# A change to a kernel

A Trainium2 kernel in Tile for eight cores. Each change is traced through the code before it is run; then its result is given, and at the end why.

## The inputs

From the reference program:

~~~python
kernel_name = 'mk_conv_preact_d4_conv_nchw2048_r4_1588b6'
~~~

The reference program's inputs, by name, type and shape, before any split over the cores:

~~~text
x: bfloat16 [4, 512, 16, 32]
L0_conv_gate_w: bfloat16 [8, 512]
L0_conv_w1: bfloat16 [8, 1024, 512]
L0_conv_w2: bfloat16 [8, 512, 1024]
L0_conv_w3: bfloat16 [8, 1024, 512]
L1_conv_w3: bfloat16 [512, 1, 3]
L1_conv_w7: bfloat16 [512, 1, 7]
L1_conv_w15: bfloat16 [512, 1, 15]
L1_conv_w_mix: bfloat16 [32, 96]
L2_conv_w3: bfloat16 [512, 1, 3]
L2_conv_w7: bfloat16 [512, 1, 7]
L2_conv_w15: bfloat16 [512, 1, 15]
L2_conv_w_mix: bfloat16 [32, 96]
L3_conv_w3: bfloat16 [512, 1, 3]
L3_conv_w7: bfloat16 [512, 1, 7]
L3_conv_w15: bfloat16 [512, 1, 15]
L3_conv_w_mix: bfloat16 [32, 96]
~~~

## The kernel

This version passes the check below.

~~~python
import contextlib
import numpy as np
import concourse.bass as bass
from concourse import mybir
from concourse.libnrt import PhysicalAddress, get_dma_mask_from_physical, logical_to_physical_core_id
BF = mybir.dt.bfloat16
F32 = mybir.dt.float32
I32 = mybir.dt.int32
U32 = mybir.dt.uint32
ALU = mybir.AluOpType
ACT = mybir.ActivationFunctionType
AX = mybir.AxisListType
GROUPS = [list(range(8))]
NT = 2048
D = 512
F = 1024
W = 96
TL = 32
CAP = 640
LEAD = 128
HP = LEAD + CAP
TAPS = (3, 7, 15)
JB = (2, 3, 5)
JU = (6, 10, 18)
J4 = (8, 12, 20)
NN = 76
NH = 12
NTOK = 304
NWARM = 4
NW1 = 4
def input_shard_spec():
    return {}
def _consts():
    p = np.arange(128)
    cb = np.zeros((128, 512), np.float32)
    cb[:, 0:128] = np.eye(128)
    cb[:, 128:256] = (p[:, None] > p[None, :])
    cb[:, 256:384] = 1.0
    cb[:, 384:512] = p[None, :]
    cf = np.zeros((128, 193), np.float32)
    cf[80:, 136] = 1.0
    cf[:, 0:128] = (p[:, None] // 16 == p[None, :] // 16) / 16.0
    cf[:, 128:136] = np.arange(8)[None]
    cf[:, 137:193] = -(np.arange(8)[None, :] > np.arange(7)[:, None]).astype(np.float32).reshape(1, 56)
    return cb, cf
def kernel(tc, ins, outs, dbg=None):
    nc = tc.nc
    V, S, PE, GP, SY = nc.vector, nc.scalar, nc.tensor, nc.gpsimd, nc.sync
    xin = ins["x"][:, :, :, :].rearrange("b t h d -> (b t) (h d)")
    cbn, cfn = _consts()
    import ml_dtypes
    btab = nc.inline_tensor(cbn.astype(ml_dtypes.bfloat16), name="btab")
    ftab = nc.inline_tensor(cfn, name="ftab")
    import ml_dtypes
    hm = np.zeros((8, 128, NN), np.float32)
    hm[0::2, :, 0:NH] = 1e28
    htab = nc.inline_tensor(hm.reshape(8, 128 * NN).astype(ml_dtypes.bfloat16), name="htab")
    with contextlib.ExitStack() as es:
        cp = es.enter_context(tc.sbuf_pool(name="cp", bufs=1))
        wk = es.enter_context(tc.sbuf_pool(name="wk", bufs=2))
        ps = es.enter_context(tc.psum_pool(name="ps", bufs=2))
        pid_s = SY.partition_id()
        pid_v = V.partition_id()
        ET = mybir.EngineType
        es.enter_context(tc.manual_schedule(engines={ET.PE, ET.Activation, ET.DVE, ET.Pool, ET.SP}))
        def evac(eng, out, in_):
            (S.copy if eng == "S" else V.tensor_copy)(out=out, in_=in_)
        x_own = cp.tile([128, 3, D], BF, name="x_own")
        SY.dma_start(x_own[:, 1:3, :], xin[bass.ds(pid_s * 256, 256), :].rearrange("(b p) d -> p b d", p=128))
        perm = cp.tile([128, 128], BF, name="perm")
        cb = cp.tile([128, 512], BF, name="cb")
        S.dma_start(cb[:], btab[:, :])
        cf = cp.tile([128, 193], F32, name="cf")
        S.dma_start(cf[:], ftab[:, :])
        gate = cp.tile([8, D], BF, name="gate")
        SY.dma_start(gate[:], ins["L0_conv_gate_w"][:, :])
        ident, tri, ones, iot = (cb[:, 128 * i:128 * i + 128] for i in range(4))
        gsum = cf[:, 0:128]
        iota8 = cf[:, 128:136]
        junk = cp.tile([128, 512], BF, name="junk")
        V.memset(junk[:], 0.0)
        xc = [cp.tile([128, HP], BF, name=f"xc{c}", tag=("Sel", "xd", "sq", "T12")[c]) for c in range(4)]
        for c in range(4):
            V.memset(xc[c][:].bitcast(F32), 0.0)
        mhalf = cp.tile([128, 4], F32, name="mhalf")
        V.memset(mhalf[:], -0.5)
        mine = cp.tile([128, 8], F32, name="mine")
        V.memset(mine[:], 0.0)
        V.memset(mine[:, bass.ds(pid_v, 1)], 1.0)
        onesn = cp.tile([128, 128], BF, name="onesn")
        GP.memset(onesn[:], 1.0 / 8192.0)
        epst = cp.tile([128, 1], F32, name="epst")
        GP.memset(epst[:], 1e-5)
        actw = wk.tile([128, 1], F32, name="actw")
        S.activation(out=actw[:], in_=mhalf[:, 0:1], func=ACT.Silu)
        w1r = cp.tile([128, 8, D], BF, name="w1r", tag="rawA")
        w32r = cp.tile([128, 2, 4096], BF, name="w32r", tag="rawBC")
        w3r = w32r[:, 0].rearrange("p (b d) -> p b d", b=8)
        w2r = w32r[:, 1].rearrange("p (b f) -> p b f", b=4)
        for w_, nm in ((w1r[:], "L0_conv_w1"), (w3r, "L0_conv_w3")):
            for h in range(2):
                SY.dma_start(w_[:, 4 * h:4 * h + 4, :], ins[nm][bass.ds(pid_s, 1), 512 * h:512 * h + 512, :].rearrange("o (b p) d -> p (o b) d", p=128))
        SY.dma_start(x_own[:, 0, :], xin[bass.ds((pid_s * 256 + (NT - 128)) % NT, 128), :])
        wmix = cp.tile([32, 3, 96], BF, name="wmix")
        traw = cp.tile([128, 3, 100], BF, name="traw")
        ROFF = (0, 12, 40)
        SOFF = (0, 24, 64)
        for l in range(3):
            SY.dma_start(wmix[:, l, :], ins[f"L{l+1}_conv_w_mix"][:, :])
            for s, k in enumerate(TAPS):
                SY.dma_start(traw[:, l, ROFF[s]:ROFF[s] + 4 * k].rearrange("p (h k) -> p h k", k=k), ins[f"L{l+1}_conv_w{k}"][:, :, :].rearrange("(h p) o k -> p h (o k)", p=128))
        def late_loads():
            SY.dma_start(hold[:], xs[1][0:1, 1, 7, :])
            SY.dma_start(w2r, ins["L0_conv_w2"][bass.ds(pid_s, 1), :, :].rearrange("o (b p) f -> p (o b) f", p=128))
            SY.dma_start(hbig[:], htab[bass.ds(pid_s, 1), :].rearrange("o (p f) -> (o p) f", p=128))
        hold = cp.tile([1, W], BF, name="hold")
        hbig = cp.tile([128, NN], BF, name="hbig")
        xs = [cp.tile([128, 2, 8, W], BF, name=f"xs{z}", tag=f"xs{z}") for z in range(2)]
        xr = [cp.tile([128, 2, 8, W], BF, name=f"xr{z}", tag=f"xr{z}") for z in range(2)]
        cnts = cp.tile([128, 8], BF, name="cnts")
        cnta = cp.tile([128, 8, 8], BF, name="cnta")
        ccx = tc.collective(replica_groups=GROUPS, shared_outs=[xr[0][:], xr[1][:], cnta[:]], sems=5)
        cc = ccx.__enter__()
        RP = cp.tile([128, 4, 3, 136], BF, name="RP")
        GP.memset(RP[:], 0.0)
        Ts = {}
        TAGS = {(1, 0): "w3T", (1, 1): "w2T", (2, 0): "xs0", (2, 1): "w1T", (2, 2): "rawBC"}
        def t_alloc(l, s, eng=GP):
            T = Ts[l, s] = cp.tile([128, 16, J4[s], 32], BF, name=f"T{l}{s}", tag=TAGS.get((l, s), f"T{l}{s}"))
            eng.memset(T[:, :, 0:2, :], 0.0)
        def warm(n, w=512):
            wup = ps.tile([128, 512], F32, name="wup", tag="Y")
            for _ in range(n):
                PE.matmul(wup[:, 0:w], lhsT=junk[:, 0:128], rhs=junk[:, 0:w], start=True, stop=True)
        for a in range(4):
            V.tensor_copy(out=perm[:, 32 * a:32 * a + 32], in_=cb[:, 32 * (3 - a):32 * (3 - a) + 32])
        warm(8)
        t_alloc(0, 2)
        gT = cp.tile([128, 4, 8], BF, name="gT")
        sg = cp.tile([128, 8], F32, name="sg")
        mrn = cp.tile([128, 3, 3], F32, name="mrn")
        Mk = cp.tile([128, 3, 8], BF, name="Mk")
        Wg = cp.tile([128, 3, 8], F32, name="Wg")
        def gating(bs, first):
            n = len(bs)
            sl_ = slice(bs[0], bs[0] + n)
            def t(name, shape, dt=F32):
                return wk.tile([128, n] + shape, dt, name=f"{name}{n}", bufs=1)
            xtp = ps.tile([128, 8, 128], BF, name="xtp", tag="Y")
            for i, b in enumerate(bs):
                for c in range(4):
                    PE.transpose(xtp[:, i * 4 + c, :], x_own[:, b, 128 * c:128 * c + 128], ident)
            xT = wk.tile([128, 8, 128], BF, name="xT", bufs=1)
            me = t("me", [2])
            if first:
                gtp = ps.tile([128, 4, 8], BF, name="gtp", tag="sm")
                for c in range(4):
                    PE.transpose(gtp[:, c, :], gate[:, 128 * c:128 * c + 128], ident[0:8, 0:8])
                scr = wk.tile([128, D], BF, name="scr", bufs=1)
                S.activation(out=scr[:], in_=x_own[:, 2, :], func=ACT.Copy, scale=1.0 / D, accum_out=me[:, 1, 0:1])
                S.activation(out=scr[:], in_=x_own[:, 2, :], func=ACT.Square, scale=D ** -0.5, accum_out=me[:, 1, 1:2])
            for i in range(n):
                S.copy(out=xT[:, 4 * i:4 * i + 4, :], in_=xtp[:, 4 * i:4 * i + 4, :])
            st6 = t("st6", [6])
            mv = t("mv", [2])
            V.bn_stats(out=st6[:, 0, :], in_=x_own[:, bs[0], :])
            V.bn_aggr(out=mv[:, 0, :], in_=st6[:, 0, :])
            V.tensor_copy(out=me[:, 0:1, 0], in_=mv[:, 0:1, 0])
            V.tensor_tensor(out=me[:, 0:1, 1], in0=mv[:, 0:1, 0], in1=mv[:, 0:1, 0], op=ALU.mult)
            V.tensor_tensor(out=me[:, 0:1, 1], in0=me[:, 0:1, 1], in1=mv[:, 0:1, 1], op=ALU.add)
            if first:
                V.tensor_copy(out=gT[:], in_=gtp[:])
            yield
            gps = ps.tile([128, 2 * n], F32, name="gps", tag="sm")
            PE.matmul(gps[:], lhsT=gsum, rhs=me[:].rearrange("p b k -> p (b k)"), start=True, stop=True)
            gm = t("gm", [2])
            V.tensor_copy(out=gm[:].rearrange("p b k -> p (b k)"), in_=gps[:])
            var = t("var", [])
            V.tensor_tensor(out=var[:], in0=gm[:, :, 0], in1=gm[:, :, 0], op=ALU.mult)
            V.tensor_scalar(out=mrn[:, sl_, 0], in0=gm[:, :, 0], scalar1=-1.0, scalar2=None, op0=ALU.mult)
            V.scalar_tensor_tensor(out=var[:], in0=gm[:, :, 1], scalar=1e-5, in1=var[:], op0=ALU.add, op1=ALU.subtract)
            GP.tensor_tensor(out=mrn[:, sl_, 1], in0=var[:], in1=mhalf[:, 0:n], op=ALU.pow)
            if not first:
                yield
            else:
                GP.tensor_tensor(out=mrn[:, sl_, 2], in0=mrn[:, sl_, 0], in1=mrn[:, sl_, 1], op=ALU.mult)
                sgp = ps.tile([128, 8], F32, name="sgp", tag="sm")
                for c in range(4):
                    PE.matmul(sgp[:], lhsT=ones, rhs=gT[:, c, :], start=(c == 0), stop=(c == 3))
                V.tensor_copy(out=sg[:], in_=sgp[:])
                wpiece(w1r, w1T, 0, 0, "S")
            lg = ps.tile([128, 3, 8], F32, name="lg", tag="sm")
            for i in range(n):
                for c in range(4):
                    PE.matmul(lg[:, i, :], lhsT=xT[:, i * 4 + c, :], rhs=gT[:, c, :], start=(c == 0), stop=(c == 3))
            m8 = t("m8", [8])
            ix = t("ix", [8], U32)
            lc = t("lc", [8])
            for i, b in enumerate(bs):
                V.scalar_tensor_tensor(out=lc[:, i, :], in0=sg[:], scalar=mrn[:, b, 0:1], in1=lg[:, i, :], op0=ALU.mult, op1=ALU.add)
            for i, b in enumerate(bs):
                V.max(out=m8[:, i, :], in_=lc[:, i, :])
            for i, b in enumerate(bs):
                V.max_index(out=ix[:, i, :], in_max=m8[:, i, :], in_values=lc[:, i, :])
            yield
            tk = t("tk", [2, 8])
            V.tensor_tensor(out=tk[:], in0=iota8.unsqueeze(1).unsqueeze(1).broadcast_to([128, n, 2, 8]), in1=ix[:, :, 0:2].unsqueeze(3).broadcast_to([128, n, 2, 8]), op=ALU.is_equal)
            V.tensor_tensor(out=Mk[:, sl_, :], in0=tk[:, :, 0, :], in1=tk[:, :, 1, :], op=ALU.add)
            yield
            if not first:
                V.tensor_tensor(out=mrn[:, sl_, 2], in0=mrn[:, sl_, 0], in1=mrn[:, sl_, 1], op=ALU.mult)
            yield
            dd = t("dd", [])
            V.tensor_tensor(out=dd[:], in0=m8[:, :, 0], in1=m8[:, :, 1], op=ALU.subtract)
            V.tensor_tensor(out=dd[:], in0=dd[:], in1=mrn[:, sl_, 1], op=ALU.mult)
            yield
            th = t("th", [])
            S.activation(out=th[:], in_=dd[:], func=ACT.Tanh, scale=0.5)
            yield
            gw = t("gw", [2])
            for k in range(2):
                V.tensor_scalar(out=gw[:, :, k], in0=th[:], scalar1=0.5 - k, scalar2=0.5, op0=ALU.mult, op1=ALU.add)
            V.tensor_tensor(out=tk[:], in0=tk[:], in1=gw[:].unsqueeze(3).broadcast_to([128, n, 2, 8]), op=ALU.mult)
            V.tensor_tensor(out=Wg[:, sl_, :], in0=tk[:, :, 0, :], in1=tk[:, :, 1, :], op=ALU.add)
            yield
        w1T = cp.tile([128, 4, F], BF, name="w1T", tag="w1T")
        w3T = cp.tile([128, 4, F], BF, name="w3T", tag="w3T")
        w2T = cp.tile([128, 8, D], BF, name="w2T", tag="w2T")
        def wpiece(wr, wT, h, c2, eng):
            tp = ps.tile([128, 2, 512], BF, name="tpw", tag="A", bufs=4)
            for c in range(2):
                for j in range(4):
                    PE.transpose(tp[:, c, 128 * j:128 * j + 128], wr[:, 4 * h + j, 128 * (2 * c2 + c):128 * (2 * c2 + c) + 128], ident)
            if eng is None:
                return tp
            evac(eng, wT[:, 2 * c2:2 * c2 + 2, 512 * h:512 * h + 512], tp[:])
        def w2piece(i, eng):
            tp = ps.tile([128, 1024], BF, name="tpw2", tag="Y")
            for f in range(2):
                for db in range(4):
                    PE.transpose(tp[:, 512 * f + 128 * db:512 * f + 128 * db + 128], w2r[:, db, 128 * (2 * i + f):128 * (2 * i + f) + 128], ident)
            evac(eng, w2T[:, 2 * i:2 * i + 2, :].rearrange("p f d -> p (f d)"), tp[:])
        G0 = gating([1, 2], True)
        next(G0)
        next(G0)
        xn0 = cp.tile([128, 2, D], BF, name="xn0")
        for b in range(2):
            GP.tensor_scalar(out=xn0[:, b, :], in0=x_own[:, 1 + b, :], scalar1=mrn[:, 1 + b, 1:2], scalar2=mrn[:, 1 + b, 2:3], op0=ALU.mult, op1=ALU.add)
        wpiece(w1r, w1T, 0, 1, "S")
        wpiece(w1r, w1T, 1, 0, "S")
        next(G0)
        SC = ps.tile([128, 3, 8], F32, name="SC", tag="sm")
        PE.matmul(SC[:, 1:3, :], lhsT=tri, rhs=Mk[:, 1:3, :], start=True, stop=False, skip_group_check=True)
        PE.matmul(SC[:, 1, :], lhsT=ones, rhs=Mk[:, 2, :], start=False, stop=True, skip_group_check=True)
        cntp = ps.tile([128, 8], F32, name="cntp", tag="sm")
        for b in (1, 2):
            PE.matmul(cntp[:], lhsT=ones, rhs=Mk[:, b, :], start=(b == 1), stop=(b == 2))
        cnt0 = cp.tile([128, 8], F32, name="cnt0")
        S.activation(out=cnt0[:], in_=cntp[:], func=ACT.Copy, bias=0.5)
        wpiece(w1r, w1T, 1, 1, "S")
        sla = wk.tile([128, 2, 8], F32, name="sla", bufs=1)
        V.tensor_scalar(out=sla[:], in0=Mk[:, 1:3, :], scalar1=1000.0, scalar2=float(W - 1 - 1000), op0=ALU.mult, op1=ALU.add)
        next(G0)
        sl2 = wk.tile([128, 16, 2], BF, name="sl2", bufs=1)
        V.tensor_tensor(out=sl2[:], in0=sla[:].rearrange("p b e -> p (b e)").unsqueeze(2).broadcast_to([128, 16, 2]), in1=SC[:, 1:3, :].rearrange("p b e -> p (b e)").unsqueeze(2).broadcast_to([128, 16, 2]), op=ALU.subtract)
        P = cp.tile([128, 2, 8, W], BF, name="P", tag="P")
        for b in range(2):
            V.tensor_tensor(out=P[:, b].rearrange("p e (x y) -> p e x y", y=2),
                            in0=iot[:, 0:W].rearrange("p (x y) -> p x y", y=2).unsqueeze(1).broadcast_to([128, 8, W // 2, 2]),
                            in1=sl2[:, 8 * b:8 * b + 8, :].unsqueeze(2).broadcast_to([128, 8, W // 2, 2]), op=ALU.is_equal)
        V.tensor_scalar(out=cnts[:], in0=cnt0[:], scalar1=float(1 << 24), scalar2=float(1 << 24), op0=ALU.add, op1=ALU.subtract)
        inc_c = cc.remote_dma_broadcast_einops(cnta[:], cnts[:], remote_sem=cc.sems[4], repeat="R p f -> S p R f")
        if True:
            incs = []
            for c in range(4):
                z, ci = c // 2, c % 2
                dps = [ps.tile([128, 4 * W], F32, name="dp", **(dict(tag="A", bufs=4) if ci else dict(tag="Y"))) for _ in range(2)]
                for b in range(2):
                    for eh in range(2):
                        PE.matmul(dps[eh][:], lhsT=xn0[:, b, 128 * c:128 * c + 128], rhs=P[:, b, 4 * eh:4 * eh + 4, :].rearrange("p e w -> p (e w)"), start=(b == 0), stop=(b == 1))
                for eh in range(2):
                    evac("SV"[eh], xs[z][:, ci, 4 * eh:4 * eh + 4, :], dps[eh][:].rearrange("p (e w) -> p e w", w=W))
                incs.append(cc.remote_dma_broadcast_einops(xr[z][:, ci], xs[z][:, ci], remote_sem=cc.sems[c], rearrange="R P S F -> S P R F"))
            cc.wait_inc(cc.sems[4], inc_c, acquire=[cnta[:]])
            for c in range(4):
                cc.wait_inc(cc.sems[c], incs[c], acquire=[xr[c // 2][:, c % 2]])
        ccx.__exit__(None, None, None)
        sfx = wk.tile([128, 7, 8], F32, name="sfx", bufs=1)
        V.scalar_tensor_tensor(out=sfx[:], in0=cnta[:, :, bass.ds(pid_v, 1)].rearrange("p s o -> p o s").broadcast_to([128, 7, 8]), scalar=float(W),
                               in1=cf[:, 137:193].rearrange("p (d s) -> p d s", d=7), op0=ALU.min, op1=ALU.mult)
        sfr = wk.tile([128, 7], F32, name="sfr", bufs=1)
        V.tensor_reduce(out=sfr[:], in_=sfx[:], axis=AX.X, op=ALU.add)
        qi = cp.tile([128, 7], I32, name="qi")
        V.tensor_scalar(out=qi[:], in0=sfr[:], scalar1=float(HP - 128), scalar2=0.0, op0=ALU.add, op1=ALU.max)
        late_loads()
        for b in range(4):
            for s, K in enumerate(TAPS):
                GP.tensor_copy(out=RP[:, b, :, SOFF[s]:SOFF[s] + 4 * JU[s]].rearrange("p l (h u) -> p l h u", u=JU[s])[:, :, :, b:b + K],
                               in_=traw[:, :, ROFF[s]:ROFF[s] + 4 * K].rearrange("p l (h k) -> p l h k", k=K))
        for h in range(2):
            for c2 in range(2):
                tpl = wpiece(w3r, w3T, h, c2, "SVSS"[2 * h + c2])
        _, qv = nc.values_load_multi_w_load_instructions(qi[0:1, :], engines=(ET.DVE, ET.PE), min_val=0, max_val=HP - 128, skip_runtime_bounds_check_because="qi is clamped at 0 and is HP - 128 less a sum of counts")
        def close_up(c, d):
            V.tensor_copy(out=xc[c][:, 32:HP][:, bass.ds(qv[d], W)] if d < 7 else xc[c][:, HP - W:HP], in_=xr[c // 2][:, c % 2, d, :])
        steps = [[(0, r), (1, r)] for r in range(4)] + [[(0, r), (1, r), (2, r - 4)] for r in range(4, 8)] + [[(2, r), (3, r - 4)] for r in range(4, 8)] + [[(3, r)] for r in range(4, 8)]
        for i, row in enumerate(steps):
            for c, r in row:
                close_up(c, 7 - r)
        wsel = cp.tile([128, 4, 408, 2], BF, name="wsel")
        def taps(h4):
            tp = ps.tile([128, 512], F32, name="tapp", tag="Y")
            for b in range(4):
                PE.matmul(tp[32 * b:32 * b + 32, 0:408], lhsT=ident[:, 32 * h4:32 * h4 + 32], rhs=RP[:, b].rearrange("p l n -> p (l n)"), start=True, stop=True, skip_group_check=True)
            S.copy(out=wsel[:, h4], in_=tp[:, 0:408].unsqueeze(2).broadcast_to([128, 408, 2]))
        wmT = cp.tile([128, 3, 3, 32], BF, name="wmT")
        mp = ps.tile([128, 9, 32], F32, name="mp", tag="sm")
        for i in range(9):
            for b in range(4):
                PE.matmul(mp[32 * b:32 * b + 32, i, :], lhsT=wmix[:, i // 3, 32 * (i % 3):32 * (i % 3) + 32], rhs=ident[0:32, 0:32], start=(i == 0), stop=(i == 8), skip_group_check=True)
        S.copy(out=wmT[:].rearrange("p l i c -> p (l i) c"), in_=mp[:])
        warm(NW1)
        G1 = gating([0], False)
        next(G1)
        rel = cp.tile([128, 3, 8], F32, name="rel")
        late = cp.tile([128, 3, 8], BF, name="late")
        lred = cp.tile([128, 1], F32, name="lred")
        full = cp.tile([128, 1], I32, name="full")
        yr2 = cp.tile([128, 4096], BF, name="yr2", tag="rawA")
        ys2 = cp.tile([128, 4096], BF, name="ys2", tag="w1T")
        YC = ((0, 256), (256, 128), (384, 128))
        ZC = ((0, 0), (0, 1), (1, 0), (2, 0))
        yr, ys = ([t_[:, 8 * c0:8 * (c0 + cw)].rearrange("p (e c) -> p e c", e=8) for c0, cw in YC] for t_ in (yr2, ys2))
        Sel = cp.tile([128, 8, 4, NN], BF, name="Sel", tag="Sel")
        sTb = {1: cp.tile([128, 8, 128], BF, name="sT1", tag="P"), 2: cp.tile([128, 8, 128], BF, name="sT2", tag="xs1"), 0: cp.tile([128, 8, 128], BF, name="sT0")}
        def sel_build(b, e4):
            for e in range(e4 * 4, e4 * 4 + 4):
                V.tensor_scalar(out=sTb[b][:, e, :], in0=iot, scalar1=rel[:, b, e:e + 1], scalar2=Wg[:, b, e:e + 1], op0=ALU.is_equal, op1=ALU.mult)
        def sel_piece(b, e4, eng):
            tp = ps.tile([128, 4, 128], BF, name="tp", tag="A", bufs=4)
            for k in range(4):
                PE.transpose(tp[:, k, :], sTb[b][:, e4 * 4 + k, :], ident)
            n0, n1, t0 = (0, NH, 80) if b == 0 else (NH + 32 * (b - 1), NH + 32 * b, 0)
            evac(eng, Sel[:, e4 * 4:e4 * 4 + 4, :, n0:n1], tp[:, :, t0:].rearrange("p e (n a) -> p e a n", a=4))
        t_alloc(0, 1)
        t_alloc(0, 0)
        cch = tc.collective(replica_groups=GROUPS, shared_outs=[yr2[:]], sems=3)
        ccy = cch.__enter__()
        def t_chunks(l, eng, s, hs=range(16)):
            if (l, s) not in Ts:
                t_alloc(l, s, eng)
            T = Ts[l, s]
            for h in hs:
                r = (16 * s + h) % 3
                o0 = l * 136 + SOFF[s] + (h // 4) * JU[s]
                eng.tensor_tensor(out=T[:, h, 2:, :].rearrange("p u (x y) -> p u x y", y=2),
                                  in0=wsel[:, h % 4, o0:o0 + JU[s], :].unsqueeze(2).broadcast_to([128, JU[s], 16, 2]),
                                  in1=wmT[:, l, r, :].rearrange("p (x y) -> p x y", y=2).unsqueeze(1).broadcast_to([128, JU[s], 16, 2]), op=ALU.mult)
                yield 0.05 + 0.0176 * JU[s]
        def all_chunks(lst):
            for l, s in lst:
                yield from t_chunks(l, V, s)
        chunks = all_chunks([(0, 2), (0, 1), (0, 0), (1, 2)])
        def fill(us):
            while us > 0:
                c = next(chunks, None)
                if c is None:
                    return
                us -= c
        hT = cp.tile([128, 8, HP], BF, name="hT", tag="hT")
        HC = CAP // 2
        SB = [(1, 0), (1, 1), (2, 0), (2, 1), (0, 0), (0, 1)]
        def extra(i):
            if i == 2:
                next(G1)
                for k in (2, 3):
                    list(t_chunks(2, GP, 0, range(k, 16, 4)))
            if i == 3:
                next(G1)
            if i == 4:
                next(G1)
                next(G1)
                V.tensor_scalar(out=Mk[:, 0, :], in0=Mk[:, 0, :], scalar1=cf[:, 136:137], scalar2=None, op0=ALU.mult)
                next(G0)
                next(G1)
            if i == 5:
                next(G0)
                next(G1)
            if i == 6:
                PE.matmul(SC[:, 0, :], lhsT=tri, rhs=Mk[:, 0, :], start=True, stop=True, skip_group_check=True)
                V.tensor_scalar(out=rel[:], in0=SC[:], scalar1=-1.0, scalar2=float(TL + W - 1), op0=ALU.mult, op1=ALU.add)
                V.tensor_tensor(out=rel[:, 0, :], in0=rel[:, 0, :], in1=cnts[:], op=ALU.subtract)
                next(G0)
            if i == 7:
                next(G1)
                V.tensor_scalar(out=late[:, 0, :], in0=rel[:, 0, :], scalar1=0.0, scalar2=None, op0=ALU.is_lt)
                V.tensor_scalar(out=late[:, 1:3, :], in0=rel[:, 1:3, :], scalar1=float(TL), scalar2=None, op0=ALU.is_lt)
                V.tensor_tensor(out=late[:], in0=late[:], in1=Mk[:], op=ALU.mult)
            if i == 14:
                lsum = ps.tile([128, 24], F32, name="lsum", tag="sm")
                PE.matmul(lsum[:], lhsT=ones, rhs=late[:].rearrange("p b e -> p (b e)"), start=True, stop=True)
                tot = wk.tile([128, 8], F32, name="tot", bufs=1)
                V.tensor_reduce(out=tot[:], in_=cnta[:].rearrange("p s e -> p e s"), axis=AX.X, op=ALU.add)
                lall = wk.tile([128, 32], F32, name="lall", bufs=1)
                V.tensor_scalar(out=lall[:, 24:32], in0=tot[:], scalar1=float(CAP), scalar2=None, op0=ALU.is_gt)
                V.tensor_copy(out=lall[:, 0:24], in_=lsum[:])
                V.tensor_reduce(out=lred[:], in_=lall[:], axis=AX.X, op=ALU.add)
                V.tensor_copy(out=full[:], in_=lred[:])
            if i < 2:
                taps(i + 2)
            if 4 <= i < 8:
                w2piece(i - 4, "S")
            if 8 <= i < 14:
                sel_build(*SB[i - 8])
            if i == 4:
                list(t_chunks(2, GP, 2))
            if 2 <= i < 8:
                fill(0.5)
        def up(pp, f, hh, c, i):
            PE.matmul(pp[i][:], lhsT=(w1T, w3T)[i][:, c, 128 * f:128 * f + 128], rhs=xc[c][:, LEAD + HC * hh:LEAD + HC * hh + HC], start=(c == 0), stop=(c == 3))
        ahead = [[ps.tile([128, HC], F32, name=f"pp{i}", tag="A", bufs=4) for i in range(2)] for _ in range(2)]
        for c in range(4):
            for hh in range(2):
                for i in range(2):
                    up(ahead[hh], 0, hh, c, i)
            if c < 2:
                taps(c)
                list(t_chunks(2, GP, 0, range(c, 16, 4)))
        for f in range(8):
            for hh in range(2):
                pp = ahead[hh] if f == 0 else [ps.tile([128, HC], F32, name=f"pp{i}", tag="A", bufs=4) for i in range(2)]
                if f:
                    for i in range(2):
                        for c in range(4):
                            up(pp, f, hh, c, i)
                sl = wk.tile([128, HC], BF, name="sl", bufs=3)
                S.activation(out=sl[:], in_=pp[0][:], func=ACT.Silu)
                V.tensor_tensor(out=hT[:, f, LEAD + hh * HC:LEAD + hh * HC + HC], in0=sl[:], in1=pp[1][:], op=ALU.mult)
                extra(2 * f + hh)
        if True:
            cc = ccy
            incs = []
            yT = [cp.tile([128, 2, HP], BF, name=f"yT{i}", tag=f"xr{i}") for i in range(2)]
            for i in range(2):
                V.memset(yT[i][:, :, 0:LEAD], 0.0)
            def to_slots(c, engs):
                z, ci = ZC[c]
                n = 8 // len(engs)
                for i, eng in enumerate(engs):
                    tp = ps.tile([128, n, 128], BF, name="tpy", tag="Y")
                    for d in range(n * i, n * i + n):
                        PE.transpose(tp[:, d - n * i, :], yT[c // 2][:, c % 2, bass.ds(qv[d], 128) if d < 7 else slice(HP - 128, HP)], ident)
                    evac(eng, ys[z][:, n * i:n * i + n, 128 * ci:128 * ci + 128], tp[:])
            def yexchange(z):
                incs.append(cc.remote_dma_broadcast_einops(yr[z], ys[z], remote_sem=cc.sems[z], rearrange="R P S F -> S P R F"))
            for c in range(4):
                for hh in range(2):
                    yp = ps.tile([128, HC], F32, name="yp", tag="A", bufs=4)
                    for f in range(8):
                        PE.matmul(yp[:], lhsT=w2T[:, f, 128 * c:128 * c + 128], rhs=hT[:, f, LEAD + HC * hh:LEAD + HC * hh + HC], start=(f == 0), stop=(f == 7))
                    evac("S", yT[c // 2][:, c % 2, LEAD + HC * hh:LEAD + HC * hh + HC], yp[:])
                    if hh == 0 and c:
                        to_slots(c - 1, "SV")
                        if c == 1:
                            t_alloc(1, 2, V)
                        if c == 2:
                            t10 = t_chunks(1, GP, 0)
                        if c > 1:
                            yexchange(c - 2)
                            for _ in range(4):
                                next(t10)
                    if c == 2 and hh == 0:
                        over = nc.values_load(full[0:1, 0:1], engines=(ET.PE, ET.Activation, ET.DVE, ET.SP, ET.Pool), min_val=0, max_val=1 << 20)
                    if 2 * c + hh < 6:
                        sel_piece(*SB[2 * c + hh], "S")
                    fill(1.3 if c < 2 else 1.0 if hh == 0 and c == 2 else 0.6)
        identp = ident.rearrange("p (n a) -> p a n", a=4)
        cpts = [ps.tile([128, NTOK], F32, name="cpt", tag="A", bufs=4) for _ in range(4)]
        def own_rows(c):
            cp3 = cpts[c][:].rearrange("p (a n) -> p a n", a=4)
            cc_ = slice(128 * c, 128 * c + 128)
            PE.matmul(cp3[:, :, 0:NH], lhsT=x_own[:, 0, cc_], rhs=identp[:, :, 20:32], start=True, stop=False, skip_group_check=True)
            for b in range(2):
                PE.matmul(cp3[:, :, NH + 32 * b:NH + 32 * b + 32], lhsT=x_own[:, 1 + b, cc_], rhs=identp, start=False, stop=False, skip_group_check=True)
        def expert_rows(c):
            z, ci = ZC[c]
            for e in range(8):
                PE.matmul(cpts[c][:], lhsT=yr[z][:, e, 128 * ci:128 * ci + 128], rhs=Sel[:, e].rearrange("p a n -> p (a n)"), start=False, stop=(e == 7), skip_group_check=True)
        xd = cp.tile([128, 4, 384], BF, name="xd", tag="xd")
        acc = cp.tile([128, 3, D], F32, name="acc", tag="w2T")
        fb = cp.tile([128, 12, 512], BF, name="fb", tag="hT")
        wge = cp.tile([128, 3, 1], F32, name="wge")
        with tc.If(over != 0, preferred_fallthrough_block=False):
            for b in range(3):
                V.tensor_scalar(out=fb[:, 0, :], in0=x_own[:, b, :], scalar1=mrn[:, b, 1:2], scalar2=mrn[:, b, 2:3], op0=ALU.mult, op1=ALU.add)
                tp = ps.tile([128, 4, 128], BF, name="tpd", tag="Y")
                for c in range(4):
                    PE.transpose(tp[:, c, :], fb[:, 0, 128 * c:128 * c + 128], ident)
                S.copy(out=xd[:, :, 128 * b:128 * b + 128], in_=tp[:])
                V.tensor_copy(out=acc[:, b, :], in_=x_own[:, b, :])
            with tc.For_i(0, 8, 1) as e:
                V.tensor_copy(out=wge[:], in_=Wg[:, :, bass.ds(e, 1)])
                with tc.For_i(0, F, 128) as f:
                    raw = fb[:, 0:3, :]
                    wt = fb[:, 6:9, :]
                    SY.dma_start(raw[:, 0, :], ins["L0_conv_w1"][bass.ds(e, 1), bass.ds(f, 128), :].rearrange("o f d -> (o f) d"))
                    SY.dma_start(raw[:, 1, :], ins["L0_conv_w3"][bass.ds(e, 1), bass.ds(f, 128), :].rearrange("o f d -> (o f) d"))
                    SY.dma_start(raw[:, 2, :].rearrange("p (b f) -> p b f", b=4), ins["L0_conv_w2"][bass.ds(e, 1), :, bass.ds(f, 128)].rearrange("o (b p) f -> p (o b) f", p=128))
                    for k in range(3):
                        tp = ps.tile([128, 4, 128], BF, name="tpd", tag="Y")
                        for c in range(4):
                            PE.transpose(tp[:, c, :], raw[:, k, 128 * c:128 * c + 128], ident)
                        evac("SVS"[k], wt[:, k, :], tp[:].rearrange("p c f -> p (c f)"))
                    pp = [ps.tile([128, 384], F32, name=f"ppd{k}", tag="sm") for k in range(2)]
                    for k in range(2):
                        for c in range(4):
                            PE.matmul(pp[k][:], lhsT=wt[:, k, 128 * c:128 * c + 128], rhs=xd[:, c, :], start=(c == 0), stop=(c == 3))
                    S.activation(out=fb[:, 9, 0:384], in_=pp[0][:], func=ACT.Silu)
                    V.tensor_tensor(out=fb[:, 10, 0:384], in0=fb[:, 9, 0:384], in1=pp[1][:], op=ALU.mult)
                    for b in range(3):
                        yb = ps.tile([128, 512], F32, name="yb", tag="Y")
                        PE.matmul(yb[:], lhsT=fb[:, 10, 128 * b:128 * b + 128], rhs=wt[:, 2, :], start=True, stop=True)
                        V.scalar_tensor_tensor(out=acc[:, b, :], in0=yb[:], scalar=wge[:, b, :], in1=acc[:, b, :], op0=ALU.mult, op1=ALU.add)
            for b in range(3):
                V.tensor_copy(out=x_own[:, b, :], in_=acc[:, b, :])
            V.memset(Sel[:], 0.0)
        to_slots(3, "SV")
        yexchange(2)
        for c in range(4):
            own_rows(c)
        for z in range(3):
            cc.wait_inc(cc.sems[z], incs[z], acquire=[yr[z]])
        cch.__exit__(None, None, None)
        expert_rows(0)
        expert_rows(1)
        fill(1.0)
        list(t10)
        t11 = t_chunks(1, GP, 1, range(12))
        t11v = t_chunks(1, V, 1, range(12, 16))
        for _ in range(2):
            next(t11)
        S.activation(out=actw[:], in_=epst[:], func=ACT.Sqrt)
        cv5 = cp.tile([128, 4, 16, NN], BF, name="cv5", tag="hT")
        xb = cp.tile([128, 16, NN], BF, name="xb0", tag="P")
        sq = cp.tile([128, 16, NN], BF, name="sq", tag="sq")[:]
        def stat_tiles():
            return [ps.tile([128, NN], F32, name=f"stp{k}", tag=("sm", "Y")[k]) for k in range(2)]
        stp = stat_tiles()
        def square(xb, h0, h1, n0):
            S.activation(out=sq[:, h0:h1, n0:], in_=xb[:, h0:h1, n0:], func=ACT.Square)
        def stats(stp, xb, heads, n0, first, last):
            for k, src in ((0, xb), (1, sq)):
                for i, h in enumerate(heads):
                    PE.matmul(stp[k][:, n0:], lhsT=onesn[:], rhs=src[:, h, n0:], start=(first and k == 0 and i == 0), stop=(last and i == len(heads) - 1), skip_group_check=True)
        def halo_stats(stp, n0):
            PE.matmul(stp[1][:, n0:NN], lhsT=ones, rhs=hbig[:, n0:], start=True, stop=False, skip_group_check=True)
        xnat = cp.tile([128, 4, 4, NN], BF, name="xnat", tag="xr1")
        sqn = sq.rearrange("p (c a) n -> p c a n", a=4)
        def relayout(c, pieces, c0=None):
            c0 = c if c0 is None else c0
            for i in pieces:
                q, hh = 3 - i // 4, i % 4
                (GP.tensor_copy if c == 3 and i > 11 else S.copy if (c == 2 and i > 11) or (c == 3 and i < 10) else V.tensor_copy)(out=xb[32 * q:32 * q + 32, 4 * c0 + hh:4 * c + 4:4, :], in_=xnat[32 * hh:32 * hh + 32, c0:c + 1, 3 - q, :])
        def nstats(c):
            for k, src in ((0, xnat), (1, sqn)):
                for a in range(4):
                    PE.matmul(stp[k][:], lhsT=onesn[:], rhs=src[:, c, a, :], start=(k == 0 and c == 0 and a == 0), stop=(c == 3 and a == 3), skip_group_check=True)
        halo_stats(stp, 0)
        for c in range(4):
            if c > 1:
                expert_rows(c)
            evac("VVSS"[c], xnat[:, c].rearrange("p a n -> p (a n)"), cpts[c][:])
            S.activation(out=sqn[:, c].rearrange("p a n -> p (a n)"), in_=cpts[c][:], func=ACT.Square)
            if c == 1:
                relayout(1, range(16), 0)
            if c == 2:
                relayout(2, range(16))
            if c > 1:
                nstats(c - 2)
        nstats(2)
        nstats(3)
        relayout(3, (10, 11, 12, 13, 14, 15, 0, 1, 2, 3))
        list(t11)
        if dbg is not None:
            SY.dma_start(dbg["x1"][:, :], xb[:].rearrange("p h n -> p (h n)"))
        def warm2():
            wt = ps.tile([128, 512], F32, name="wt", tag="Y")
            for _ in range(NWARM):
                PE.matmul(wt[:], lhsT=ident, rhs=cb[:], start=True, stop=True)
        warm2()
        for l in range(3):
            n0 = 4 * l
            nw = NN - n0
            ng = 19 - l
            red = wk.tile([128, 2, 19], F32, name="red")
            for k in range(2):
                V.tensor_reduce(out=red[:, k, l:], in_=stp[k][:, n0:].rearrange("p (g f) -> p g f", f=4), axis=AX.X, op=ALU.add)
            m2 = wk.tile([128, 19], F32, name="m2")
            S.activation(out=m2[:, l:], in_=red[:, 0, l:], func=ACT.Square)
            vv = wk.tile([128, 19], F32, name="vv")
            V.scalar_tensor_tensor(out=vv[:, l:], in0=red[:, 1, l:], scalar=1e-5, in1=m2[:, l:], op0=ALU.add, op1=ALU.subtract)
            rn = wk.tile([128, 19], F32, name="rn")
            re = wk.tile([128, 2, 19, 4], BF, name="re")
            S.copy(out=re[:, 1, l:, :], in_=red[:, 0, l:].unsqueeze(2).broadcast_to([128, ng, 4]))
            V.reciprocal(out=rn[:, l:], in_=vv[:, l:])
            if l == 0:
                relayout(3, range(4, 7))
            S.activation(out=re[:, 0, l:, :], in_=rn[:, l:].unsqueeze(2).broadcast_to([128, ng, 4]), func=ACT.Sqrt)
            if l == 0:
                relayout(3, range(7, 10))
            ref = re[:].rearrange("p k g f -> p k (g f)")
            xn = cv5[:, 2 + l % 2]
            def center(g):
                hs = slice(4 * g, 4 * g + 4)
                V.tensor_tensor(out=xn[:, hs, n0:], in0=xb[:, hs, n0:], in1=ref[:, 1, n0:].unsqueeze(1).broadcast_to([128, 4, nw]), op=ALU.subtract)
            def scale(g):
                hs = slice(4 * g, 4 * g + 4)
                V.tensor_tensor(out=xn[:, hs, n0:], in0=xn[:, hs, n0:], in1=ref[:, 0, n0:].unsqueeze(1).broadcast_to([128, 4, nw]), op=ALU.mult)
            GO = ((0, 1, 2, 3), (1, 2, 3, 0), (3, 0, 1, 2))[l]
            center(GO[0])
            scale(GO[0])
            center(GO[1])
            center(GO[2])
            scale(GO[1])
            scale(GO[2])
            center(GO[3])
            scale(GO[3])
            n1 = n0 + 4
            if l < 2:
                xb2 = cv5[:, l]
                stp = stat_tiles()
                halo_stats(stp, n1)
            else:
                xb2 = cp.tile([128, 16, NN], BF, name="xb3", tag="xr0")[:]
                of = outs[0][:, :, :, :].rearrange("b t h d -> (b t) (h d)").rearrange("(s n a) c -> n s a c", s=8, a=4)
                PIECE = ((0, 0, 64), (8, 0, 64))
                fo = [cp.tile([w, 4, 8, 32], BF, name=f"fo{i}", tag=("Sel", "xs1", "xr1")[i]) for i, (h, c, w) in enumerate(PIECE)]
                fin = [cp.tile([PIECE[i][2], 8, 1024], BF, name=f"fin{i}", tag=tag) for i, tag in enumerate(("T01", "w3T"))]
                cco = es.enter_context(tc.collective(replica_groups=GROUPS, shared_outs=[t_[:] for t_ in fin], sems=2))
                def to_tokens(i, h0, nh, c0, w, eng, tag):
                    tp = ps.tile([w, 4, 128], F32, name="tpo", tag=tag)
                    for k in range(nh):
                        PE.matmul(tp[:, k, :], lhsT=xb2[:, h0 + k, NH + c0:NH + c0 + w], rhs=perm[:], start=(k == 0), stop=(k == nh - 1), skip_group_check=True)
                    evac(eng, fo[i][:, :, h0 % 8:h0 % 8 + nh, :], tp[:, 0:nh].rearrange("p h (a d) -> p a h d", a=4))
                def send(i):
                    for arm in tc.SwitchCoreId([ET.Pool], n=256):
                        me = arm.logical % 8
                        phys = [logical_to_physical_core_id(arm.logical - me + r, arm.node_id_4) for r in range(8)]
                        masks = [get_dma_mask_from_physical(p, phys[0]) for p in phys]
                        to = PhysicalAddress.from_phys(phys[0], node_id=arm.node_id_4)
                        if me:
                            cco.remote_dma(fin[i][:, me, :], fo[i][:].rearrange("p a h d -> p (a h d)"), remote_sem=cco.sems[i], pid=to.pnc, routing_id=to.rid, dma_engine_mask=masks[me])
                        else:
                            cco.wait_entry_barrier(synchronizes=[fin[i][:, 1:, :]])
                            cco.wait_inc(cco.sems[i], sum(bin(m).count("1") for m in masks[1:]), acquire=[fin[i][:, 1:, :]])
            def conv(cv, h0, nh, c0, w, res, mid):
                first = True
                for hh in range(nh):
                    if hh == nh // 2:
                        mid()
                    h = h0 + hh
                    o = cv[:, hh, c0:c0 + w]
                    if res:
                        PE.matmul(o, lhsT=ident, rhs=xb[:, h, c0:c0 + w], start=first, stop=False, skip_group_check=True)
                        first = False
                    for i3 in range(3):
                        i_ = 3 * h + i3
                        s, hs = i_ // 16, i_ % 16
                        J = JB[s]
                        Th = Ts[l, s][:, hs, :, :].rearrange("p u d -> p (u d)")
                        for j in range(J):
                            jj = J - 1 - j
                            rhs = xn[:, hs, c0 - j:c0 + w - j]
                            PE.matmul(o, lhsT=Th[:, 128 * jj:128 * jj + 128], rhs=rhs, start=first, stop=(hh == nh - 1 and i3 == 2 and jj == 0), skip_group_check=True)
                            first = False
            def add(cv, h0, nh, c0, w):
                V.tensor_tensor(out=xb2[:, h0:h0 + nh, c0:c0 + w], in0=cv[:, :, c0:c0 + w], in1=xb[:, h0:h0 + nh, c0:c0 + w], op=ALU.add)
            if l == 2:
                SEG = ((0, 4, 4, 0, 64), (0, 0, 4, 0, 64), (1, 12, 4, 0, 64), (1, 8, 2, 0, 64), (1, 10, 2, 0, 64))
                def mid_of(k):
                    def mid():
                        if 1 <= k < 3:
                            to_tokens(*SEG[k - 1], "S", ("Y", "sm")[k % 2])
                            if k == 2:
                                send(0)
                        if k == 4:
                            to_tokens(*SEG[2], "S", "sm")
                    return mid
                for k, (i, h0, nh, c0, w) in enumerate(SEG):
                    cv = ps.tile([128, nh, NN], F32, name="cv", tag="A", bufs=4)
                    conv(cv, h0, nh, NH + c0, w, False, mid_of(k))
                    add(cv, h0, nh, NH + c0, w)
                to_tokens(*SEG[3], "V", "Y")
                to_tokens(*SEG[4], "S", "sm")
                send(1)
                break
            HG = ((12, 4), (8, 4), (4, 4), (2, 2), (0, 2)) if l else ((0, 4), (4, 4), (8, 4), (12, 2), (14, 2))
            pe_res = ((4,), (3, 4))[l]
            for g, (h0, nh) in enumerate(HG):
                cv = ps.tile([128, nh, NN], F32, name="cv", tag="A", bufs=4)
                conv(cv, h0, nh, n1, NN - n1, g in pe_res, lambda: None)
                if g in pe_res:
                    S.copy(out=xb2[:, h0:h0 + nh, n1:], in_=cv[:, :, n1:])
                    S.activation(out=sq[:, h0:h0 + nh, n1:], in_=cv[:, :, n1:], func=ACT.Square)
                else:
                    add(cv, h0, nh, n1, NN - n1)
                    if l == 0:
                        fill(0.9)
                        next(t11v)
                    square(xb2, h0, h0 + nh, n1)
                if True:
                    for gps_ in {1: ((0,),), 2: ((1,),), 4: ((2, 3), (4,))}.get(g, ()):
                        stats(stp, xb2, [h for gp in gps_ for h in range(HG[gp][0], sum(HG[gp]))], n1, gps_ == (0,), gps_ == (4,))
            if l == 0:
                fill(99)
                list(t_chunks(2, GP, 1))
            warm2()
            xb = xb2
        def own(eng, i):
            h, c, w = PIECE[i]
            eng.dma_start(of[c:c + w, 0, :, 32 * h:32 * h + 256], fo[i][:].rearrange("p a h d -> p a (h d)"))
        def others(eng, i, a):
            h, c, w = PIECE[i]
            eng.dma_start(of[c:c + w, 1:, a, 32 * h:32 * h + 256], fin[i][:, 1:, 256 * a:256 * a + 256])
        for i in range(2):
            with tc.If(pid_s == 0):
                own(SY, i)
                for a in range(4):
                    others(SY, i, a)
~~~

## The check

Each version is built for the chip and then run in the instruction-level simulator with its race detector on. The run must end, and the outputs must be finite and agree with the reference within bounds. A version can fail by a data race, a semaphore race, a deadlock, NaN or inf, wrong values, a read of memory that it has not written, or a refusal by the build. The simulator fills memory that was never written with NaN and refuses most reads of bytes that still belong to an earlier tile. Tile gives a tile its slot at its first write; tiles of one tag take their slots in the order in which the code first writes them, while other ready work may be reordered; a deadlock over slots is found when the kernel is built.

## Change 1, to the kernel above

~~~diff
--- before.py
+++ after.py
@@ -476,58 +476,20 @@
                     fill(1.3 if c < 2 else 1.0 if hh == 0 and c == 2 else 0.6)
         identp = ident.rearrange("p (n a) -> p a n", a=4)
         cpts = [ps.tile([128, NTOK], F32, name="cpt", tag="A", bufs=4) for _ in range(4)]
-        def own_rows(c):
+        def own_rows(c, last=False):
             cp3 = cpts[c][:].rearrange("p (a n) -> p a n", a=4)
             cc_ = slice(128 * c, 128 * c + 128)
             PE.matmul(cp3[:, :, 0:NH], lhsT=x_own[:, 0, cc_], rhs=identp[:, :, 20:32], start=True, stop=False, skip_group_check=True)
             for b in range(2):
-                PE.matmul(cp3[:, :, NH + 32 * b:NH + 32 * b + 32], lhsT=x_own[:, 1 + b, cc_], rhs=identp, start=False, stop=False, skip_group_check=True)
+                PE.matmul(cp3[:, :, NH + 32 * b:NH + 32 * b + 32], lhsT=x_own[:, 1 + b, cc_], rhs=identp, start=False, stop=last and b == 1, skip_group_check=True)
         def expert_rows(c):
             z, ci = ZC[c]
             for e in range(8):
                 PE.matmul(cpts[c][:], lhsT=yr[z][:, e, 128 * ci:128 * ci + 128], rhs=Sel[:, e].rearrange("p a n -> p (a n)"), start=False, stop=(e == 7), skip_group_check=True)
-        xd = cp.tile([128, 4, 384], BF, name="xd", tag="xd")
-        acc = cp.tile([128, 3, D], F32, name="acc", tag="w2T")
-        fb = cp.tile([128, 12, 512], BF, name="fb", tag="hT")
-        wge = cp.tile([128, 3, 1], F32, name="wge")
-        with tc.If(over != 0, preferred_fallthrough_block=False):
-            for b in range(3):
-                V.tensor_scalar(out=fb[:, 0, :], in0=x_own[:, b, :], scalar1=mrn[:, b, 1:2], scalar2=mrn[:, b, 2:3], op0=ALU.mult, op1=ALU.add)
-                tp = ps.tile([128, 4, 128], BF, name="tpd", tag="Y")
-                for c in range(4):
-                    PE.transpose(tp[:, c, :], fb[:, 0, 128 * c:128 * c + 128], ident)
-                S.copy(out=xd[:, :, 128 * b:128 * b + 128], in_=tp[:])
-                V.tensor_copy(out=acc[:, b, :], in_=x_own[:, b, :])
-            with tc.For_i(0, 8, 1) as e:
-                V.tensor_copy(out=wge[:], in_=Wg[:, :, bass.ds(e, 1)])
-                with tc.For_i(0, F, 128) as f:
-                    raw = fb[:, 0:3, :]
-                    wt = fb[:, 6:9, :]
-                    SY.dma_start(raw[:, 0, :], ins["L0_conv_w1"][bass.ds(e, 1), bass.ds(f, 128), :].rearrange("o f d -> (o f) d"))
-                    SY.dma_start(raw[:, 1, :], ins["L0_conv_w3"][bass.ds(e, 1), bass.ds(f, 128), :].rearrange("o f d -> (o f) d"))
-                    SY.dma_start(raw[:, 2, :].rearrange("p (b f) -> p b f", b=4), ins["L0_conv_w2"][bass.ds(e, 1), :, bass.ds(f, 128)].rearrange("o (b p) f -> p (o b) f", p=128))
-                    for k in range(3):
-                        tp = ps.tile([128, 4, 128], BF, name="tpd", tag="Y")
-                        for c in range(4):
-                            PE.transpose(tp[:, c, :], raw[:, k, 128 * c:128 * c + 128], ident)
-                        evac("SVS"[k], wt[:, k, :], tp[:].rearrange("p c f -> p (c f)"))
-                    pp = [ps.tile([128, 384], F32, name=f"ppd{k}", tag="sm") for k in range(2)]
-                    for k in range(2):
-                        for c in range(4):
-                            PE.matmul(pp[k][:], lhsT=wt[:, k, 128 * c:128 * c + 128], rhs=xd[:, c, :], start=(c == 0), stop=(c == 3))
-                    S.activation(out=fb[:, 9, 0:384], in_=pp[0][:], func=ACT.Silu)
-                    V.tensor_tensor(out=fb[:, 10, 0:384], in0=fb[:, 9, 0:384], in1=pp[1][:], op=ALU.mult)
-                    for b in range(3):
-                        yb = ps.tile([128, 512], F32, name="yb", tag="Y")
-                        PE.matmul(yb[:], lhsT=fb[:, 10, 128 * b:128 * b + 128], rhs=wt[:, 2, :], start=True, stop=True)
-                        V.scalar_tensor_tensor(out=acc[:, b, :], in0=yb[:], scalar=wge[:, b, :], in1=acc[:, b, :], op0=ALU.mult, op1=ALU.add)
-            for b in range(3):
-                V.tensor_copy(out=x_own[:, b, :], in_=acc[:, b, :])
-            V.memset(Sel[:], 0.0)
+        for c in range(4):
+            own_rows(c)
         to_slots(3, "SV")
         yexchange(2)
-        for c in range(4):
-            own_rows(c)
         for z in range(3):
             cc.wait_inc(cc.sems[z], incs[z], acquire=[yr[z]])
         cch.__exit__(None, None, None)
@@ -540,7 +502,6 @@
         for _ in range(2):
             next(t11)
         S.activation(out=actw[:], in_=epst[:], func=ACT.Sqrt)
-        cv5 = cp.tile([128, 4, 16, NN], BF, name="cv5", tag="hT")
         xb = cp.tile([128, 16, NN], BF, name="xb0", tag="P")
         sq = cp.tile([128, 16, NN], BF, name="sq", tag="sq")[:]
         def stat_tiles():
@@ -565,12 +526,14 @@
             for k, src in ((0, xnat), (1, sqn)):
                 for a in range(4):
                     PE.matmul(stp[k][:], lhsT=onesn[:], rhs=src[:, c, a, :], start=(k == 0 and c == 0 and a == 0), stop=(c == 3 and a == 3), skip_group_check=True)
+        def to_channels(c):
+            evac("VVSS"[c], xnat[:, c].rearrange("p a n -> p (a n)"), cpts[c][:])
+            S.activation(out=sqn[:, c].rearrange("p a n -> p (a n)"), in_=cpts[c][:], func=ACT.Square)
         halo_stats(stp, 0)
         for c in range(4):
             if c > 1:
                 expert_rows(c)
-            evac("VVSS"[c], xnat[:, c].rearrange("p a n -> p (a n)"), cpts[c][:])
-            S.activation(out=sqn[:, c].rearrange("p a n -> p (a n)"), in_=cpts[c][:], func=ACT.Square)
+            to_channels(c)
             if c == 1:
                 relayout(1, range(16), 0)
             if c == 2:
@@ -578,6 +541,53 @@
             if c > 1:
                 nstats(c - 2)
         nstats(2)
+        xd = cp.tile([128, 4, 384], BF, name="xd", tag="xd")
+        acc = cp.tile([128, 3, D], F32, name="acc", tag="rawA")
+        fb = cp.tile([128, 12, 512], BF, name="fb", tag="hT")
+        wge = cp.tile([128, 3, 1], F32, name="wge")
+        with tc.If(over != 0, preferred_fallthrough_block=False):
+            for b in range(3):
+                V.tensor_scalar(out=fb[:, 0, :], in0=x_own[:, b, :], scalar1=mrn[:, b, 1:2], scalar2=mrn[:, b, 2:3], op0=ALU.mult, op1=ALU.add)
+                tp = ps.tile([128, 4, 128], BF, name="tpd", tag="A", bufs=4)
+                for c in range(4):
+                    PE.transpose(tp[:, c, :], fb[:, 0, 128 * c:128 * c + 128], ident)
+                S.copy(out=xd[:, :, 128 * b:128 * b + 128], in_=tp[:])
+                V.tensor_copy(out=acc[:, b, :], in_=x_own[:, b, :])
+            with tc.For_i(0, 8, 1) as e:
+                V.tensor_copy(out=wge[:], in_=Wg[:, :, bass.ds(e, 1)])
+                with tc.For_i(0, F, 128) as f:
+                    raw = fb[:, 0:3, :]
+                    wt = fb[:, 6:9, :]
+                    SY.dma_start(raw[:, 0, :], ins["L0_conv_w1"][bass.ds(e, 1), bass.ds(f, 128), :].rearrange("o f d -> (o f) d"))
+                    SY.dma_start(raw[:, 1, :], ins["L0_conv_w3"][bass.ds(e, 1), bass.ds(f, 128), :].rearrange("o f d -> (o f) d"))
+                    SY.dma_start(raw[:, 2, :].rearrange("p (b f) -> p b f", b=4), ins["L0_conv_w2"][bass.ds(e, 1), :, bass.ds(f, 128)].rearrange("o (b p) f -> p (o b) f", p=128))
+                    for k in range(3):
+                        tp = ps.tile([128, 4, 128], BF, name="tpd", tag="A", bufs=4)
+                        for c in range(4):
+                            PE.transpose(tp[:, c, :], raw[:, k, 128 * c:128 * c + 128], ident)
+                        evac("SVS"[k], wt[:, k, :], tp[:].rearrange("p c f -> p (c f)"))
+                    pp = [ps.tile([128, 384], F32, name=f"ppd{k}", tag="A", bufs=4) for k in range(2)]
+                    for k in range(2):
+                        for c in range(4):
+                            PE.matmul(pp[k][:], lhsT=wt[:, k, 128 * c:128 * c + 128], rhs=xd[:, c, :], start=(c == 0), stop=(c == 3))
+                    S.activation(out=fb[:, 9, 0:384], in_=pp[0][:], func=ACT.Silu)
+                    V.tensor_tensor(out=fb[:, 10, 0:384], in0=fb[:, 9, 0:384], in1=pp[1][:], op=ALU.mult)
+                    for b in range(3):
+                        yb = ps.tile([128, 512], F32, name="yb", tag="A", bufs=4)
+                        PE.matmul(yb[:], lhsT=fb[:, 10, 128 * b:128 * b + 128], rhs=wt[:, 2, :], start=True, stop=True)
+                        V.scalar_tensor_tensor(out=acc[:, b, :], in0=yb[:], scalar=wge[:, b, :], in1=acc[:, b, :], op0=ALU.mult, op1=ALU.add)
+            for b in range(3):
+                V.tensor_copy(out=x_own[:, b, :], in_=acc[:, b, :])
+            halo_stats(stp, 0)
+            for c in range(4):
+                cpts[c] = ps.tile([128, NTOK], F32, name="cptd", tag="A", bufs=4)
+                own_rows(c, True)
+                to_channels(c)
+                if c < 3:
+                    nstats(c)
+            relayout(1, range(16), 0)
+            relayout(2, range(16))
+        cv5 = cp.tile([128, 4, 16, NN], BF, name="cv5", tag="hT")
         nstats(3)
         relayout(3, (10, 11, 12, 13, 14, 15, 0, 1, 2, 3))
         list(t11)
~~~

### Trace

**Step 1. Hunks.**
- `own_rows` gains `last=False`; it changes only the `stop` flag of the b == 1 matmul into `cpts[c]` (PSUM tag A).
- The overflow block (`xd`, `acc`, `fb`, `wge`, `tc.If`) leaves its place before `to_slots(3)`. The four `own_rows` calls now precede `to_slots(3)` and `yexchange(2)`.
- `cv5` (tag hT) is created later.
- `to_channels(c)` holds the two former ScalarE/VectorE lines: `xnat[:, c]` and `sqn[:, c]` from `cpts[c]`.
- The overflow block returns after `nstats(2)`. `acc` moves from tag w2T to rawA, and its PSUM tiles move from Y and sm to A. `V.memset(Sel[:], 0.0)` gives way to a recomputation of `cpts`, `xnat`, `sqn`, `stp` and part of `xb`.

**Step 2. Does `own_rows` before `to_slots(3)` starve on slots?** Tag A has four banks. The last earlier tenants are the `yp` tiles and the `sel_piece` tiles. `cpts[0..3]` need all four to be evacuated, the last being `yp` for c = 3, hh = 1. Its evacuation, `evac("S", yT[c // 2]...)`, precedes on the ScalarE queue and depends only on earlier PE work. `to_slots(3)` uses tag Y. PE therefore waits for something that does not wait on PE. `x_own` is complete long before. This move closes.

**Step 3. Accumulation bits in `cpts`.** For c = 0, the first matmul writes `cp3[:, :, 0:12]` with start=True, which clears the bank's bits over four quadrants. The next two write columns 12:44 and 44:76 of each of four rows, with bits clear, so they overwrite. Then 4 × 76 = 304 columns are all written. The expert matmuls add. In the branch the same three matmuls go into a new `cptd` tile with no experts, so all 304 columns hold the plain rows of `x_own`. The `stop` bit has no effect on the data, as the Trainium skill's PSUM page says of `last_mm`.

**Step 4. Tag w2T against T11.** `TAGS` gives (1, 1) the tag "w2T", and `next(t11)` twice writes T11 before the branch now stands. An `acc` left on w2T would have wanted a slot held by a tile still being filled. The new line says `tag="rawA"`. Tenants of rawA in order are `w1r`, `yr2`, `acc`. Bytes per partition: 8 × 512 × 2 = 8192, 4096 × 2 = 8192, 3 × 512 × 4 = 6144, so it fits. The last readers of `yr2` are `expert_rows(2)` (z = 1) and `expert_rows(3)` (z = 2), both before the branch in program order. Remote writes into it were awaited for z = 0, 1, 2 by `cc.wait_inc(cc.sems[z], incs[z], acquire=[yr[z]])`, and the collective has exited. No later write can land in `acc`.

**Step 5. The other tags.** `fb` on hT: 12 × 512 × 2 = 12288, equal to `hT` at 8 × 768 × 2. `hT` was last read by the down-projection matmuls. `cv5` is first written by `center` in l = 0, after the branch, and its creation now stands after it, so the order hT, fb, cv5 holds. `xd` on tag xd follows `xc[1]`, last read in `up`. Tag sq is separate, and `sq` is already live; the branch writes the same tile object. Tag P: `P`, `sT1`, `xb`; the branch writes `xb` only. No tag receives its tiles out of order.

**Step 6. PSUM inside the branch.** `stp` holds one sm bank and one Y bank across it. For its new tiles the branch uses only A. The original `cpts` have their last reads in `to_channels(3)`, before the branch. Loop trip by hand: three `tpd`, two `ppd`, three `yb`: eight tiles over four slots. At most `pp[0]` and `pp[1]` must live together, and every `tpd` is evacuated before the matmul that uses `wt`. Each `yb` is consumed by the following `scalar_tensor_tensor`. The first `cptd` waits for an old tenant whose reader is already queued; each `cptd` is read by `to_channels(c)` directly after. Sizes: 384 × 4 = 1536 and 512 × 4 = 2048, within one bank. No cycle appears.

**Step 7. Does the statistic restart properly?** Branch not taken: `halo_stats`, then `nstats(0)` at c = 2, `nstats(1)` at c = 3, `nstats(2)`, then `nstats(3)` after. Same sum as before.
Branch taken: `halo_stats(stp, 0)` has start=True on `stp[1]`, all 76 columns, discarding the old sum. `nstats(0)` has start=True for k == 0, c == 0, a == 0 on `stp[0]`, also all 76 columns. `stp[1]` continues from the halo value. Then c = 1 and 2 inside, and c = 3 after the join with the `xnat[:, 3]` just rewritten. `if c < 3: nstats(c)` leaves c = 3 out, so it is counted once. All matmuls are on PE, which starts and completes matmuls in order, and no engine reads `stp` until `red`.

**Step 8. Is `xb` wholly refreshed?** `relayout(1, range(16), 0)` writes c = 0 and 1, `relayout(2, range(16))` writes c = 2. For c = 3, no piece was written before the branch; pieces 10 to 15 and 0 to 3 follow it, and 4 to 9 come in l = 0. All read the new `xnat`. The removed Sel clearing could matter only if an expert sum were added afterward, and none is: `expert_rows` is not called in or after the branch.

**Step 9. Inputs of the branch.** `over` was loaded for PE, ScalarE, VectorE, SP and Pool at c == 2, so every engine that meets the branch has it. `mrn`, `Wg` and `x_own` are untagged tiles still holding their values; `x_own` is overwritten from `acc` before the new `own_rows`, and the earlier PE reads of it are tile dependencies. `raw` is filled by three DMAs into rows 0 to 2 of `fb`; `wt` uses 6 to 8; rows 9 and 10 take 384 columns, matching reads 128 * b with b ≤ 2. No read lacks a writer.

**Step 10. ScalarE tables.** The Sqrt preload now precedes a branch that runs Silu. The later Sqrt needs its set again if the branch was taken. The tables page and the ScalarE page of the Trainium skill say the back end places loads per block and before each activation that needs one, so the preload's position costs time rather than values. How the simulator models a join, the Trainium skill does not say.

**Step 11. Operands and neighbours.** `to_channels` is defined after `xnat`, `sqn` and `cpts`, before its first use; rebinding `cpts[c]` in the list is seen by both closures. GpSimd gets no PSUM operand: its only `relayout` pieces are c == 3, i > 11, SBUF to SBUF. No wait was removed with the block; the collective's waits stay in place, and the branch now lies outside that collective.

**Step 12. Weighing.** No fault followed. The riskiest new access is the write of `acc` into yr2's bytes, closed by the three `wait_inc` lines and by the expert matmuls preceding the branch. Second is the restart of an open accumulation in `stp`, closed by the two start=True matmuls that cover all 76 columns. What remains is how the builder treats PSUM tiles live across a branch. The forecast is a pass.

Verdict before the run: it passes the check (chance of passing: 83 in 100).

### Result

The version passed the check.

## Why change 1 passed

A near version deadlocked:

~~~text
concourse.bass_interp.DeadlockException: Deadlock detected!
Tile tpd_1383 (needed by I-1355, BassTileLoopBlock from kernel.py::556) is waiting for a slot of tag 'Y' of pool 'ps' (bufs=2); only 1 of that tag's slots is held (by stp1_1243), but this control-flow block can't start until as many are free as its body uses.
If the tiles on a line above must be live at the same time, raise bufs= for their tag or give some of them another tag.
Core 0, ins I-1422, InstTensorCopy from kernel.py::580 deadlocked waiting for instruction I-1415, InstTensorScalarPtr from kernel.py::578 to complete in instruction I-1422
[cut]
~~~

From that version to this one:

~~~diff
--- before.py
+++ after.py
@@ -549,5 +549,5 @@
             for b in range(3):
                 V.tensor_scalar(out=fb[:, 0, :], in0=x_own[:, b, :], scalar1=mrn[:, b, 1:2], scalar2=mrn[:, b, 2:3], op0=ALU.mult, op1=ALU.add)
-                tp = ps.tile([128, 4, 128], BF, name="tpd", tag="Y")
+                tp = ps.tile([128, 4, 128], BF, name="tpd", tag="A", bufs=4)
                 for c in range(4):
                     PE.transpose(tp[:, c, :], fb[:, 0, 128 * c:128 * c + 128], ident)
@@ -563,5 +563,5 @@
                     SY.dma_start(raw[:, 2, :].rearrange("p (b f) -> p b f", b=4), ins["L0_conv_w2"][bass.ds(e, 1), :, bass.ds(f, 128)].rearrange("o (b p) f -> p (o b) f", p=128))
                     for k in range(3):
-                        tp = ps.tile([128, 4, 128], BF, name="tpd", tag="Y")
+                        tp = ps.tile([128, 4, 128], BF, name="tpd", tag="A", bufs=4)
                         for c in range(4):
                             PE.transpose(tp[:, c, :], raw[:, k, 128 * c:128 * c + 128], ident)
@@ -574,5 +574,5 @@
                     V.tensor_tensor(out=fb[:, 10, 0:384], in0=fb[:, 9, 0:384], in1=pp[1][:], op=ALU.mult)
                     for b in range(3):
-                        yb = ps.tile([128, 512], F32, name="yb", tag="Y")
+                        yb = ps.tile([128, 512], F32, name="yb", tag="A", bufs=4)
                         PE.matmul(yb[:], lhsT=fb[:, 10, 128 * b:128 * b + 128], rhs=wt[:, 2, :], start=True, stop=True)
                         V.scalar_tensor_tensor(out=acc[:, b, :], in0=yb[:], scalar=wge[:, b, :], in1=acc[:, b, :], op0=ALU.mult, op1=ALU.add)
~~~

The place most likely to break is the moved overflow block's PSUM demand. At its new position, after `nstats(2)`, `stp` is still live: `stat_tiles` gives its two tiles tags sm and Y, and `nstats(3)` and the l = 0 `tensor_reduce` use them after the block.

The near version kept `tpd` and `yb` on tag Y (bufs=2). Its message states the rule: the loop block "can't start until as many are free as its body uses". `stp1_1243` held one of the two Y slots, so only one was free, and its release lies after the block. The message does not print the body's need; likely it is two. The InstTensorCopy line that follows is a consequence: the copy of `acc` waits for an instruction inside the block that cannot start.

The passing version writes `tag="A", bufs=4` for `tpd` and `yb`, as it already does for `pp`. The four A slots held only the old `cpts`, whose last readers, `to_channels(0)` to `to_channels(3)`, stand before the block, so all four can be freed. `cptd` is written after the loop.

In the earlier kernel `tpd` and `yb` stood on Y and `ppd` on sm safely, because the block preceded `stp = stat_tiles()`.

Values hold because `own_rows(c, True)`, `to_channels(c)`, `halo_stats(stp, 0)` and `nstats(c)` redo the sums. Whether the check's input takes that branch is not printed.

On a chip. No chip run of this version is shown, and a pass in the simulator leaves that open.

The trace in hindsight. Step 6 decided it: `stp` holds one sm and one Y bank, "the branch uses only A", and `cpts` are read out before. It argued by which tiles live together, whereas the message shows the loop block claiming its slots at entry; the conclusion stands because all four A slots can be free.

Step 6's count of three `tpd`, two `ppd` and three `yb` agrees with the diff: the pair keeps the name `ppd{k}` and its tag changes to A, so the total of eight holds.

Step 4's 8192, 8192 and 6144 bytes and step 5's 12288 recount correctly. Step 12 left open PSUM tiles live across a branch; the pass settles that the builder accepts it.

To carry over. When a Tile block with a loop is moved past the creation of a longer-lived PSUM tile, count for each tag the slots that the loop body's new tiles use against those free at entry, since the loop block waits for all of them before it starts.
